# A change to a kernel

A Trainium2 kernel in raw Bass. Each change is traced through the code before it is run; then its result is given, and at the end why.

## The inputs

From the reference program:

~~~python
kernel_name = 'mk_macaron_d1_jaxref_r4_98a085'
_drawn_inputs = setup_inputs
def setup_inputs(seed: int=0):
    np.random.seed(seed)
    _w = jnp.asarray
    def _L0_attn_setup():
        import jax, jax.numpy as jnp
        import numpy as np
        B, T = (4, 512)
        D_MODEL = 256
        N_HEADS = 8
        HEAD_DIM = 64
        KV_LRANK = 64
        def _orthogonalize_per_head(w):
            chunks = w.reshape(N_HEADS, HEAD_DIM, D_MODEL)
            def ns(m):
                A = m @ m.T
                Bm = 1.5 * jnp.eye(HEAD_DIM, dtype=m.dtype) - 0.5 * A
                return Bm @ m
            return jax.vmap(ns)(chunks).reshape(w.shape)
        key = jax.random.key(seed)
        ks = jax.random.split(key, 6)
        def lin(k, out_dim, in_dim):
            bound = 1.0 / np.sqrt(in_dim)
            return jax.random.uniform(k, (out_dim, in_dim), jnp.float32, -bound, bound)
        Wq = _orthogonalize_per_head(lin(ks[0], N_HEADS * HEAD_DIM, D_MODEL))
        return {'x': jax.random.normal(ks[1], (B, T, D_MODEL), jnp.float32), 'Wq': Wq, 'Wkv_down': lin(ks[2], KV_LRANK, D_MODEL), 'Wk_up': lin(ks[3], N_HEADS * HEAD_DIM, KV_LRANK), 'Wv_up': lin(ks[4], N_HEADS * HEAD_DIM, KV_LRANK), 'Wo': lin(ks[5], D_MODEL, N_HEADS * HEAD_DIM)}
    _L0_attn_in = _L0_attn_setup()
    def _L0_ffn_setup():
        import jax, jax.numpy as jnp
        import numpy as np
        B, S, H, I, E = (2, 1024, 256, 128, 8)
        key = jax.random.key(seed)
        ks = jax.random.split(key, 5)
        scale_h = 1.0 / np.sqrt(H)
        scale_i = 1.0 / np.sqrt(I)
        return {'hidden_states': jax.random.normal(ks[0], (B, S, H), dtype=jnp.float32), 'gate_w': jax.random.normal(ks[1], (E, H), dtype=jnp.float32) * scale_h, 'w_gate': jax.random.normal(ks[2], (E, I, H), dtype=jnp.float32) * scale_h, 'w_up': jax.random.normal(ks[3], (E, I, H), dtype=jnp.float32) * scale_h, 'w_down': jax.random.normal(ks[4], (E, H, I), dtype=jnp.float32) * scale_i}
    _L0_ffn_in = _L0_ffn_setup()
    _d = {'L0_attn_x': _L0_attn_in['x'], 'L0_attn_Wq': _L0_attn_in['Wq'], 'L0_attn_Wkv_down': _L0_attn_in['Wkv_down'], 'L0_attn_Wk_up': _L0_attn_in['Wk_up'], 'L0_attn_Wv_up': _L0_attn_in['Wv_up'], 'L0_attn_Wo': _L0_attn_in['Wo'], 'L0_ffn_gate_w': _L0_ffn_in['gate_w'], 'L0_ffn_w_gate': _L0_ffn_in['w_gate'], 'L0_ffn_w_up': _L0_ffn_in['w_up'], 'L0_ffn_w_down': _L0_ffn_in['w_down']}
    _x0 = _d['L0_attn_x']
    _d['L0_attn_x'] = jax.random.normal(jax.random.fold_in(jax.random.key(seed), 1), (4, 1024, 256), dtype=_x0.dtype)
    del _x0
    return _d
def setup_inputs(seed=0):
    import zlib
    import numpy as np
    out = dict(_drawn_inputs(seed))
    spreads = {}
    factors = {'L0_attn_Wq': 3.989,
     'L0_attn_Wkv_down': 4.05,
     'L0_attn_Wk_up': 3.821,
     'L0_attn_Wv_up': 3.5,
     'L0_attn_Wo': 3.448}
    for name, (base, spread) in spreads.items():
        noise = np.random.default_rng([zlib.crc32(name.encode()), seed]).standard_normal(out[name].shape)
        drawn = base * np.exp(spread * noise) if base else spread * noise
        out[name] = jnp.asarray(drawn.astype(out[name].dtype))
    for name, factor in factors.items():
        out[name] = (out[name] * factor).astype(out[name].dtype)
    return out
~~~

## The kernel

This version passes the check below. Parts that the changes do not touch are left out, as marked.

~~~python
from contextlib import ExitStack
import concourse.bass as bass
from concourse import mybir
from concourse.alu_op_type import AluOpType as ALU
ACT = mybir.ActivationFunctionType
F32 = mybir.dt.float32
BF16 = mybir.dt.bfloat16
F32R = mybir.dt.float32r
I32 = mybir.dt.int32
AX_X = mybir.AxisListType.X
ds = bass.ds
P = 128
D = 256
DC = D // P
BATCH = 4
SEQ = 1024
TOK = BATCH * SEQ
NT = TOK // P
HEADS = 8
HD = 64
PAIRS = HEADS // 2
EXPERTS = 8
# ... lines 23 to 25 left out
HALF = 512
QT = SEQ // P
KT = SEQ // P
STEPS = 2 * KT
BLOCKS = STEPS // 2
MAXES = QT * 2
LOADS = 4
LAG = 3
# ... lines 34 to 39 left out
RING = 4
ROW_PAIRS = QT // 2
# ... lines 42 to 45 left out
XS = D + 4
SCALE_AT, SHIFT_AT, ID_AT = D, D + 1, D + 2
AHEAD = BATCH // 2 * QT
AHEAD_TILES = AHEAD + EXPERTS - 1
LATE_TILES = NT - AHEAD + EXPERTS - 1
SLOT_TILES_2 = AHEAD_TILES + LATE_TILES
SLOT_TILES = SLOT_TILES_2
# ... lines 53 to 55 left out
AHEAD_PAIRS = AHEAD // 2
EARLY_GROUPS = 5
# ... lines 58 to 71 stand in the diff
    with ExitStack() as ctx:
        def sb(name, shape, dt=F32):
            return ctx.enter_context(nc.sbuf_tensor(name, shape, dt))
        sems = {}
        def sem(name):
            if name not in sems:
                sems[name] = ctx.enter_context(nc.semaphore(name))
            return sems[name]
# ... lines 80 to 89 left out
        arena_b = sb("arena_b", [P, 8192])
# ... lines 91 to 97 left out
        keys_max_next = sb("keys_max_next", [P, SEQ], F32R)
        keys_max_now = sb("keys_max_now", [P, SEQ], F32R)
        w_qk = sb("w_qk", [P, DC, PAIRS, P])
        w_vo = sb("w_vo", [P, PAIRS, D])
        ident = sb("ident", [P, P])
        before = sb("before", [P, P])
# ... lines 104 to 112 left out
        rows_store = sb("rows_store", [P, RING, 2 * D])
# ... lines 114 to 131 left out
        q_hi, q_lo = q_split[:, :, 0, :], q_split[:, :, 1, :]
# ... lines 133 to 145 left out
        prob_sum = arena_b[:, 6144:8192].rearrange("p (b a n) -> p b a n", b=2, a=2)
        take_at = [0]
        def take(n, w):
# ... lines 149 to 155 stand in the diff
        denom = rows_store[:, 2:4, :]
        silu_g = take(2, INNER)
        hid = take(2, INNER)
        y_rows = take(RING, D)
        rows_t = take(2, D)
# ... lines 161 to 175 left out
        def rows_sent(n):
            h, m = n // AHEAD_PAIRS, n % AHEAD_PAIRS
            return sem(f"in{RING + m % RING}_f2" if h else f"stored{m % RING}_f1"), 16 * (m // RING + 1)
        def loaded_before(j):
            return len(range(AHEAD_TILES, SLOT_TILES)[(j - AHEAD_TILES) % RING::RING]) if j < RING \
                else AHEAD_PAIRS // RING
        scaled_2 = arena_b[:, 6176:7200].rearrange("p (k n) -> p k n", k=RING)
        rows_t_2 = arena_b[:, 7200:7712].rearrange("p (b n) -> p b n", b=2)
        hid_t_2 = arena_b[:, 7712:7968].rearrange("p (b n) -> p b n", b=2)
        silu_g_2 = arena_b[:, 2112:2368].rearrange("p (b n) -> p b n", b=2)
# ... lines 186 to 194 stand in the diff
        banks = [ps[i][:, j, :] for i in range(3) for j in range(2)] + [ps_o[:, :], ps_x[:, :]]
        ps_s = ps[0:2]
        ps_m = [ps[2][:, j, :] for j in range(2)]
        head_rows = [slice(a * HD, (a + 1) * HD) for a in range(2)]
        x_tiles = x_in.rearrange("b (t p) d -> p (b t) d", p=P)
        out_tiles = out.rearrange("b (t p) d -> p (b t) d", p=P)
        def x_tile(t):
            return x_res[:, ds(t * XS, D)] if not isinstance(t, int) else x_res[:, t * XS:t * XS + D]
        x_all = x_res[:, :].rearrange("p (t n) -> p t n", n=XS)
# ... lines 204 to 208 left out
        def pe_router(pe):
# ... lines 210 to 213 left out
            def turn(q):
                if q >= 2:
                    pe.wait_ge(sem("x_copied"), DC * (q - 1))
# ... lines 217 to 221 left out
            def logits_of(q0):
                pe.wait_ge(sem("x_copied"), DC * (q0 + 2))
# ... lines 224 to 228 left out
                last.then_inc(sem("logit_rows"), 1)
# ... lines 230 to 243 left out
            pe.wait_ge(sem("x_loaded2"), 16)
            turn(4)
# ... lines 246 to 253 stand in the diff
            pe_tokens(pe, 0)
            logits_of(6)
            back(1)
        def act_router(act):
            def copy_rows(n):
                act.wait_ge(sem("logit_rows"), 2 * n + 2)
                nc.scalar.activation(logit_rows[:, n, :], banks[6 + n], ACT.Copy).then_inc(sem("logit_rows_copied"), 1)
            def columns(q):
                for c in range(DC):
                    act.wait_ge(sem("x_turned"), DC * q + c + 1)
                    if q >= 4:
                        act.wait_ge(sem("logit_rows"), (q - 4) // 2 + 1)
                    nc.scalar.activation(x_cols[q % 4][:, c, :], banks[2 * (q % 2) + c], ACT.Copy) \
# ... lines 267 to 282 stand in the diff
            dve.wait_ge(sem("gate_sum"), 1)
# ... lines 284 to 288 left out
            def stats_of(g):
                dve.wait_ge(sem(f"x_loaded{g}"), 16)
                for t in range(g * NT // LOADS, (g + 1) * NT // LOADS):
                    tile_stats(t, "f1")
# ... lines 293 to 301 left out
            dve_weight_late(dve, "f1a", 0, AHEAD)
            dve_starts_late(dve, "f1a", 0, AHEAD, 0, small[:, 5, :])
            dve.wait_ge(sem("tables"), 3)
            dve_slots_late(dve, "f1a", 0, AHEAD)
# ... lines 306 to 314 stand in the diff
            link_count[0] += 1
            ins.then_inc(sem("dve_link"), 1)
            nc.vector.wait_ge(sem("dve_link"), link_count[0])
        def tile_stats(t, tag):
            nc.vector.bn_stats(stats[:, ds(t, 1), :], x_tile(t)).then_inc(sem(f"stats_{tag}"), 1)
# ... lines 320 to 322 left out
        def dve_variance(dve, tag, t0, t1):
            dve.wait_ge(sem(f"stats_{tag}"), t1)
            total, diff, var = (st[:, j, t0:t1] for j in range(3))
            half = stats[:, t0:t1, :]
            nc.vector.tensor_tensor(total, half[:, :, 1], half[:, :, 4], ALU.add)
            link(nc.vector.tensor_tensor(diff, half[:, :, 1], half[:, :, 4], ALU.subtract))
            nc.vector.tensor_tensor(var, half[:, :, 2], half[:, :, 5], ALU.add)
            link(nc.vector.tensor_tensor(diff, diff, diff, ALU.mult))
            link(nc.vector.tensor_scalar(var, var, 1.0 / D, EPS, ALU.mult, ALU.add))
            link(nc.vector.scalar_tensor_tensor(var, diff, 0.25, var, ALU.mult, ALU.add))
            nc.vector.tensor_copy(diff, var).then_inc(sem(f"var_{tag}"), 1)
# ... lines 334 to 344 left out
        def act_std(act, tag, t0=0, t1=NT, part=0):
            act.wait_ge(sem(f"var_{tag}"), part + 1)
            nc.scalar.activation(st[:, 3, t0:t1], st[:, 1, t0:t1], ACT.Sqrt).then_inc(sem(f"std_{tag}"), 1)
        def dve_logits(dve, n):
            dve.wait_ge(sem("logit_f1"), n + 1)
            half = logits[:, n * NT * EXPERTS // 2:(n + 1) * NT * EXPERTS // 2]
# ... lines 351 to 379 left out
            in_tile, ids = (scratch(SPACE["f1b" if h else "f1a"][1], n * AHEAD_TILES, AHEAD_TILES) for n in range(2))
# ... lines 381 to 383 left out
                .then_inc(sem("token_of_f1"), 1)
# ... lines 385 to 391 left out
        def scratch(bank, at, n, shape=None):
# ... lines 393 to 490 left out
                .then_inc(sem("scale_late"), 1)
            nc.vector.tensor_tensor(x_all[:, t0:t1, SHIFT_AT], weight, st[:, 5, t0:t1], ALU.mult) \
                .then_inc(sem("scale_late"), 1)
# ... lines 494 to 499 left out
            dve.wait_ge(sem("scale_late"), 2 * TURN[g])
            dve.wait_ge(sem("ranks_late"), TURN[g])
            nc.vector.tensor_copy(ranks, scratch(RANKS[g], 0, n + 1, EXPERTS)).then_inc(sem("ranks_kept_late"), 1)
            dve.wait_ge(sem("ranks_kept_late"), TURN[g])
# ... lines 504 to 530 left out
        def pe_ranks_late(pe, g, n):
            pe.wait_ge(sem("halves_made"), 2)
            pe.wait_ge(sem("one_hot_late"), 2 * TURN[g])
            hot = hot_late[:, 0:n + 1, :].rearrange("p t e -> p (t e)")
            width = (n + 1) * EXPERTS
            ranks = RANKS[g]
            nc.tensor.matmul(ranks[:, 0:width], before_h[:, :], hot, start=True, stop=True, skip_group_check=True)
            for s in range(EXPERTS, width, EXPERTS):
                last = nc.tensor.matmul(ranks[:, s:width], ones_h[:, :], hot[:, 0:width - s], start=False, stop=True,
                                        skip_group_check=True)
            last.then_inc(sem("ranks_late"), 1)
# ... lines 542 to 577 left out
        def pe_tokens(pe, h):
            pe.wait_ge(sem("hot_id_f1"), 2 * h + 2)
            for i in range(AHEAD):
                if i % QT == 0:
                    pe.wait_ge(sem("hot_lo_f1"), 2 * h + i // QT + 1)
# ... lines 583 to 585 left out
            last.then_inc(sem("tokens_f1"), 1)
        def act_hot_id(act, h):
# ... lines 588 to 603 stand in the diff
                sp.wait_ge(sem("scaled_f1"), 2 * n + 2)
                sp.dma_start(scaled_x[n // AHEAD_PAIRS][row:row + 2 * P, :].rearrange("(j p) d -> p j d", j=2),
                             rows_store[:, n % RING, :].rearrange("p (j d) -> p j d", j=2)) \
                    .then_inc(rows_sent(n)[0], 16)
        def pool_sorted_rows(pool):
            for t in range(SLOT_TILES):
                h, k = t // AHEAD_TILES, t % RING
                if t % AHEAD_TILES == 0:
                    for n in range(RING):
                        sent, count = rows_sent(h * AHEAD_PAIRS + AHEAD_PAIRS - RING + n)
                        pool.wait_ge(sent, count)
                    pool.wait_ge(sem("token_of_f1"), h + 1)
                if t >= RING:
                    pool.wait_ge(sem("in_turned"), t - RING + 1)
# ... lines 618 to 645 stand in the diff
            for t in range(TILES[tag] + LAG + 1):
                tile(t, t % RING_2, t < TILES[tag])
        def pe_experts(pe, tag):
# ... lines 649 to 690 left out
            def tile(t, k, ahead):
# ... lines 692 to 705 left out
                if in_range(t - 1):
                    turn_hidden(t - 1, (k - 1) % RING_2)
# ... lines 708 to 714 stand in the diff
                if t == TOKENS_AT:
                    pe_tokens(pe, 1)
# ... lines 717 to 721 left out
        def act_experts(act, tag):
# ... lines 723 to 725 left out
            def y_out(t, k):
                act.wait_ge(sem("down"), t + 1)
                if t >= RING:
                    sent, count = y_sent(t - RING)
                    act.wait_ge(sent, count)
# ... lines 731 to 738 left out
            def store(t, k):
                h, row = t // AHEAD_TILES, t % AHEAD_TILES * P
                act.wait_ge(sem("y_ready_f1"), t + 1)
                act.dma_start(sorted_y[h][row:row + P, :], y_rows[:, k, :]).then_inc(y_sent(t)[0], 16)
            def scale_in(t, k):
# ... lines 744 to 746 left out
                row = row_in(k)
                nc.scalar.activation(scaled_2[:, k % RING, :], row[:, 0:D], ACT.Identity,
                                     bias=row[:, SHIFT_AT:SHIFT_AT + 1],
                                     scale=row[:, SCALE_AT:SCALE_AT + 1]).then_inc(sem("scaled_f2"), 1)
            def copy_hidden(t, k):
                act.wait_ge(sem("hid_turned"), t + 1 + DONE[tag])
                if old(t, 2):
# ... lines 754 to 759 stand in the diff
                    if in_range(t - LAG):
                        y_out(t - LAG, (k - LAG) % RING)
                    if in_range(t - LAG - 1):
                        store(t - LAG - 1, (k - LAG - 1) % RING)
                    inside(t)
                else:
                    if in_range(t + 3):
                        scale_in(t + 3, (k + 3) % RING_2)
# ... lines 768 to 779 stand in the diff
                for t in range(3):
                    scale_in(t, t)
            expert_tiles(act, tag, tile)
        def dve_experts(dve, tag):
# ... lines 784 to 786 left out
            def copy_in(t, k):
# ... lines 788 to 790 left out
                nc.vector.tensor_copy(turned[:, k % 2, :], banks[k % 2][:, 0:D]).then_inc(sem("rows"), 1)
# ... lines 792 to 802 left out
            def finish_row(t, k):
                dve.wait_ge(sem("down"), t + 1 + DONE["f2"])
                row = row_in(k)[:, 0:D]
# ... lines 806 to 820 left out
            def inside(t):
# ... lines 822 to 836 left out
                elif t == TOKENS_AT + 1:
                    dve_tokens(dve, 1)
                elif t == TOKENS_AT + 2:
# ... lines 840 to 847 stand in the diff
                elif t == 3:
# ... lines 849 to 855 left out
        def pool_scatter(pool, g, t):
            pool.indirect_dma_start(sorted_x[:, :], bass.IndirectOffsetOnAxis(ap=slots[:, t:t + 1], axis=0),
                                    x_all[:, t, :], None).then_inc(sem(f"sorted_{g}"), 16)
        def pool_row_out(pool, t):
            rows, row = out.rearrange("b s d -> (b s) d"), row_in(t % RING_2)
# ... lines 861 to 864 left out
        def pool_late(pool):
            pool.wait_ge(sem("blanked"), 64)
            pool.wait_ge(sem("scale_late"), 2 * TURN["a"])
            pool.wait_ge(sem("slots_late"), TURN["a"])
            for t in range(AHEAD):
                pool_scatter(pool, "a", t)
            pool.wait_ge(sem("scale_late"), 2 * TURN["b"])
            pool.wait_ge(sem("slots_late"), TURN["b"])
# ... lines 873 to 876 left out
        def sp_sorted_rows(sp):
            sp.wait_ge(sem("sorted_a"), 16 * AHEAD)
            for t in range(SLOT_TILES_2):
# ... lines 880 to 885 left out
                if t >= RING_2:
                    sent, count = row_out(t - RING_2)
# ... lines 888 to 890 left out
            for t in range(SLOT_TILES_2 - RING_2, SLOT_TILES_2):
                sent, count = row_out(t)
                sp.wait_ge(sent, count + 16)
        def pool_gather(pool):
            for t in range(AHEAD_TILES - RING, AHEAD_TILES):
                sent, count = y_sent(t)
# ... lines 897 to 914 left out
        def dve_gathered(dve, i, k):
            t = RING * i + k
            dve.wait_ge(sem(f"gathered{k}"), 16 * i + 16)
            nc.vector.tensor_tensor(x_tile(t), rows_back[:, k, :], x_tile(t), ALU.add).then_inc(sem("ffn_added"), 1)
            dve.wait_ge(sem("ffn_added"), t + 1)
            tile_stats(t, "att")
# ... lines 921 to 923 left out
                tile_stats(t, "att")
        def pe_queries(pe, slot, c, tokens, bank):
            for d in range(DC):
                last = nc.tensor.matmul(bank, w_qk[:, d, slot, :], xn_t[:, d, ds(tokens, HALF)],
                                        start=(d == 0), stop=(d == DC - 1))
            last.then_inc(sem("q_made"), 1)
        def act_queries(act, slot, c, n, bank):
            act.wait_ge(sem("q_made"), n + 1)
            nc.scalar.activation(q_hi[:, slot, c * HALF:(c + 1) * HALF], bank, ACT.Copy).then_inc(sem("q_hi"), 1)
        def dve_queries(dve, slot, c, n, bank):
            cols = slice(c * HALF, (c + 1) * HALF)
            dve.wait_ge(sem("q_hi"), n + 1)
            nc.vector.tensor_tensor(q_lo[:, slot, cols], bank, q_hi[:, slot, cols].bitcast(F32), ALU.subtract) \
                .then_inc(sem("q_lo"), 1)
        def pe_max(pe, slot, m, keys, taken, bank):
            qt, half = m // 2, m % 2
            if taken:
                pe.wait_ge(sem("max_taken"), taken)
            for a, h in enumerate(head_rows):
                last = nc.tensor.matmul(bank[:, a, :], q_hi[h, slot, qt * P:(qt + 1) * P],
                                        keys[h, half * HALF:(half + 1) * HALF], start=True, stop=True)
            last.then_inc(sem("max_scores"), 1)
        def dve_max(dve, m, n, bank):
            dve.wait_ge(sem("max_scores"), n + 1)
            nc.vector.tensor_reduce(maxes[:, 2 * m:2 * m + 2], bank[:, :, :], AX_X, ALU.max) \
                .then_inc(sem("max_taken"), 1)
        def dve_shift(dve, n, u, c):
            dve.wait_ge(sem("max_taken"), n)
# ... lines 952 to 957 left out
        def pe_shift(pe, u, c):
            pe.wait_ge(sem("shift_made"), u + 1)
            nc.tensor.transpose(ps_x[0:QT, 0:P], top_q[:, c * QT:(c + 1) * QT], ident[:, :]) \
                .then_inc(sem("shift_turned"), 1)
# ... lines 962 to 979 left out
        def act_norm_rows(act, nb, i):
            act.wait_ge(sem("rows_turned"), ROW_PAIRS * nb + i - 1)
            for j in range(2):
                t = QT * nb + 2 * i + j
                nc.scalar.activation(row_pairs[:, i % 2, j * D:(j + 1) * D], x_tile(t), ACT.Identity,
                                     bias=st[:, 5, ds(t, 1)], scale=st[:, 4, ds(t, 1)]).then_inc(sem("rows_ready"), 1)
# ... lines 986 to 1002 left out
        def act_latents(act, nb, j, bank):
            act.wait_ge(sem("lat_made"), 2 * nb + j + 1)
            nc.scalar.activation(row_pairs[:, j, :], bank, ACT.Copy).then_inc(sem("lat_f"), 1)
            nc.scalar.activation(keys_max_next[:, j * HALF:(j + 1) * HALF], bank, ACT.Copy).then_inc(sem("lat_hi"), 1)
        def dve_keys(dve, nb, j, bank):
# ... lines 1008 to 1012 left out
            dve.wait_ge(sem("lat_hi"), n)
# ... lines 1014 to 1026 left out
        def dve_latent_rows(dve, nb, j, bank):
            dve.wait_ge(sem("lat_turned"), 2 * nb + j + 1)
            nc.vector.tensor_copy(latent_next[:, 4 * j:4 * j + 4, :],
                                  bank.rearrange("p (g n) -> p g n", g=4)[:, :, 0:HD]).then_inc(sem("lat_rows"), 1)
# ... lines 1031 to 1052 stand in the diff
            def batch(b):
                first_batch = isinstance(b, int) and b == 0
# ... lines 1055 to 1059 left out
                def max_next(p):
                    return not (last_batch and p == PAIRS - 1)
# ... lines 1062 to 1083 left out
                def values(p, s):
# ... lines 1085 to 1089 left out
                    for a, h in enumerate(head_rows):
                        src = prob_sum[:, c, a, :] if kt == 0 else prob(2 * p + c, kt)[:, a, :]
# ... lines 1092 to 1101 left out
                    pe.wait_ge(sem("q_lo"), 2 * PAIRS * b + 2 * (p + 2) + c + 1)
# ... lines 1103 to 1135 left out
                def after_values(p, d):
# ... lines 1137 to 1154 left out
                    if d == 1:
# ... lines 1156 to 1158 left out
                        if p:
                            if not last_batch and p in (1, 2):
                                pe.wait_ge(sem("lat_rows"), 2 * (b + 1) + p)
# ... lines 1162 to 1168 left out
                    if d in QUERY_BLOCKS and queries_next(p):
# ... lines 1170 to 1172 left out
                        elif p == 0 and not last_batch:
                            pe.wait_ge(sem("columns_ready"), ROW_PAIRS * (b + 2))
# ... lines 1175 to 1178 left out
                    if d == 5:
# ... lines 1180 to 1186 left out
                        if last_batch and p == ROUTE_PAIR:
                            pe.wait_ge(sem("ranks_kept_late"), TURN["a"])
                        denominators(p, 0)
                    if d == 6 and max_next(p):
                        den_copied(p, 0)
# ... lines 1192 to 1216 stand in the diff
                    if t >= 2:
                        pe.wait_ge(sem("att_added"), QT * b + t - 1)
                    else:
                        pe.wait_ge(sem("max_taken"), MAXES * PAIRS * b + MAXES * (PAIRS + (not last_batch)))
# ... lines 1221 to 1225 left out
                def late_turn(i):
                    pe.wait_ge(sem("att_added"), QT * b + 2 * i + 2)
# ... lines 1228 to 1249 left out
                pe.wait_ge(sem("att_added"), QT * b + QT)
# ... lines 1251 to 1254 left out
        def act_attention(act):
            act_std(act, "att", 0, QT)
            for i in range(ROW_PAIRS):
                act_columns(act, 0, i, banks[i])
# ... lines 1259 to 1266 stand in the diff
                sent, count = y_sent(t)
                act.wait_ge(sent, count)
            def batch(b):
                first_batch = isinstance(b, int) and b == 0
# ... lines 1271 to 1275 left out
                def max_next(p):
                    return not (last_batch and p == PAIRS - 1)
                def queries_next(p):
                    return not (last_batch and p >= PAIRS - 2)
                def exps(p, s):
# ... lines 1281 to 1293 left out
                    dst = prob_sum[:, c, :, :] if kt == 0 else prob(k, kt)
                    nc.scalar.activation(dst, ps_s[n % 2][:, :, :], ACT.Exp, scale=SCALE).then_inc(sem("exp_done"), 1)
# ... lines 1296 to 1363 left out
                if last_batch:
                    for i in range(PAIRS):
                        act.wait_ge(sem("late_turned"), i + 1)
                        nc.scalar.activation(late_cols[:, i, :, :].rearrange("p c n -> p (c n)"),
                                             ps_s[i // 2][:, i % 2, :], ACT.Copy).then_inc(sem("late_copied"), 1)
                    act_std(act, "f2", AHEAD, NT, 1)
            for b in range(BATCH):
                batch(b)
# ... lines 1372 to 1401 stand in the diff
                first_batch = isinstance(b, int) and b == 0
# ... lines 1403 to 1407 left out
                def max_next(p):
                    return not (last_batch and p == PAIRS - 1)
# ... lines 1410 to 1422 left out
                def norm_part(p, d):
# ... lines 1424 to 1427 left out
                    if d == 4 and p:
                        normalize(p - 1, 1, 0, HALF)
                    if d in (6, 7):
                        invert(p, 0, (d - 6) * HALF // 2, HALF // 2, 4 * p + 2 if d == 7 else 0)
# ... lines 1432 to 1443 stand in the diff
                        if not last_batch and p in (1, 2) and d == 1:
# ... lines 1445 to 1452 left out
                        if last_batch and p == ROUTE_PAIR:
# ... lines 1454 to 1458 left out
                            elif d == 4:
                                dve_weight_late(dve, "a", 0, AHEAD)
                                dve_starts_late(dve, "a", *run_a, small[:, 5, :])
# ... lines 1462 to 1474 stand in the diff
                    nc.vector.tensor_tensor(x, x, ps_m[t % 2][:, 0:D], ALU.add).then_inc(sem("att_added"), 1)
                    dve.wait_ge(sem("att_added"), QT * b + t + 1)
                    tile_stats(b * QT + t, "f2")
                if not first_batch and not last_batch:
# ... lines 1479 to 1493 left out
        def pool_attention(pool):
            def batch(b):
                first_batch = isinstance(b, int) and b == 0
# ... lines 1497 to 1513 left out
            for t in range(SLOT_TILES - RING, SLOT_TILES):
                sent, count = y_sent(t)
# ... lines 1516 to 1518 left out
        def sp_attention(sp):
            def batch():
                for src, dst in ((keys_next[:, :, :], keys_now[:, :, :]), (latent_next[:, :, :], latent_now[:, :, :]),
                                 (keys_max_next[:, :], keys_max_now[:, :])):
                    sp.dma_start(dst.bitcast(F32), src.bitcast(F32)).then_inc(sem("batch_ready"), 16)
            sp.wait_ge(sem("lat_rows"), 2)
# ... lines 1525 to 1552 left out
        @block.gpsimd
        def _(pool):
# ... lines 1555 to 1560 stand in the diff
            pool.memset(before[:, :], 0.0).then_inc(sem("filled"), 1)
            pool.wait_ge(sem("filled"), 3)
            mask(ident, ALU.not_equal, "masks", 1.0, ident[:, :])
            mask(before, ALU.is_ge, "masks", 1.0, before[:, :])
            pool.iota(small[:, 7, :], [[-1, EXPERTS]], base=EXPERTS, channel_multiplier=0,
                      allow_small_or_imprecise_dtypes=True).then_inc(sem("masks"), 1)
            for table, pattern, slope in ((count_p, [[1, P]], 0), (row0, [[P, SLOT_TILES_2]], 0), (my_p, [[0, 1]], 1)):
                pool.iota(table[:, :], pattern, base=0, channel_multiplier=slope,
                          allow_small_or_imprecise_dtypes=True).then_inc(sem("tables"), 1)
            pool.memset(blank[:, :], 0.0).then_inc(sem("blank"), 1)
            pool.wait_ge(sem("blank"), 1)
            pool.iota(blank[:, ID_AT:ID_AT + 1].bitcast(I32), [[0, 1]], base=NOWHERE, channel_multiplier=0) \
                .then_inc(sem("blank"), 1)
            pool.memset(x_all[:, :, D:XS], 0.0).then_inc(sem("x_tail"), 1)
            pool.wait_ge(sem("x_tail"), 1)
            pool.iota(x_all[:, :, ID_AT].bitcast(I32), [[P, NT]], base=0, channel_multiplier=1) \
# ... lines 1577 to 1598 left out
        def _(act):
# ... lines 1600 to 1607 stand in the diff
            act_router(act)
            act_experts(act, "f1")
# ... lines 1610 to 1613 left out
        def _(pe):
            pe.wait_ge(sem("consts_loaded"), 48)
            pe.wait_ge(sem("masks"), 3)
# ... lines 1617 to 1623 stand in the diff
                for i in range(PAIRS):
                    last = nc.tensor.matmul(LATE_LOGITS[QUAD * i:QUAD * (i + 1), :], gate_c[:, c, :],
                                            late_cols[:, i, c, :], start=(c == 0), stop=(c == DC - 1))
# ... lines 1627 to 1660 left out
~~~

## The check

Each version is built for the chip and then run in the instruction-level simulator with its race detector on. The run must end, and the outputs must be finite and agree with the reference within bounds. A version can fail by a data race, a semaphore race, a deadlock, NaN or inf, wrong values, a read of memory that it has not written, or a refusal by the build. The simulator fills memory that was never written with NaN and refuses most reads of bytes that still belong to an earlier tile.

## Change 1, to the kernel above

~~~diff
--- before.py
+++ after.py
@@ -58,14 +58,18 @@
 EARLY = RING * EARLY_GROUPS
 JOINED = NT // 2
 MAX_PIECES = MAXES // BLOCKS
-BACK = QT + ROW_PAIRS + 2
+FIRST_MAXES = MAXES // 2
+FIRST_QUERIES = (0, 1, 6, 0)
+EXTRA_BLOCKS = 2
 TILES = {"f1": SLOT_TILES, "f2": SLOT_TILES_2}
 DONE = {"f1": 0, "f2": SLOT_TILES}
 TURN = {"f1a": 1, "f1b": 2, "a": 3, "b": 4}
 BACK_AT = SLOT_TILES - 3
+BACK_TILES = SLOT_TILES + LAG + 1 - BACK_AT
 RANKS_AT = 1
 TOKENS_AT = 10
-FOLD_AT = 18
+FOLD_AT = 11
+ROWS_AT, ROWS_TILES = 2, 12
 QUARTERS = HALF // P
 PROBS = 4
 def build(nc, x_in, gate_t, w_gu, w_dn, w_q, w_k, w_v, w_o_t, w_kvd, out):
@@ -149,7 +153,7 @@
             a = take_at[0]
             take_at[0] += n * w
             return arena_b[:, a:a + n * w].rearrange("p (b n) -> p b n", b=n)
-        q_raw, k_raw, v_raw, o_raw = take(PAIRS, D), take(PAIRS, HD), take(PAIRS, HD), take(PAIRS, D)
+        q_raw, k_raw, v_raw, o_raw = take(PAIRS, D), take(PAIRS, P), take(PAIRS, P), take(PAIRS, D)
         rows_back = take(RING, D)
         rows_in = take(RING, D)
         x_col = rows_store[:, 0:2, :]
@@ -186,9 +190,9 @@
         hid_2 = arena_b[:, 2368:2624].rearrange("p (b n) -> p b n", b=2)
         EXPERT_ROWS = {"f1": (rows_in, rows_t, silu_g, hid, hid_t), "f2": (scaled_2, rows_t_2, silu_g_2, hid_2, hid_t_2)}
         late_cols = hot_store[:, :].rearrange("p (i c n) -> p i c n", i=PAIRS, c=DC)
-        x_cols = [arena_b[:, 2560 + n * DC * HALF:2560 + (n + 1) * DC * HALF].rearrange("p (c n) -> p c n", c=DC)
+        x_cols = [arena_b[:, 3072 + n * DC * HALF:3072 + (n + 1) * DC * HALF].rearrange("p (c n) -> p c n", c=DC)
                   for n in range(4)]
-        logit_rows = arena_b[:, 6656:6656 + 2 * HALF].rearrange("p (g n) -> p g n", g=2)
+        logit_rows = arena_b[:, 7168:7168 + 2 * HALF].rearrange("p (g n) -> p g n", g=2)
         ps = [ctx.enter_context(nc.psum_tensor(f"ps{i}", [P, 2, HALF], F32)) for i in range(3)]
         ps_o = ctx.enter_context(nc.psum_tensor("ps_o", [P, HALF], F32))
         ps_x = ctx.enter_context(nc.psum_tensor("ps_x", [P, HALF], F32))
@@ -246,8 +250,8 @@
             logits_of(2)
             turn(5)
             back(0)
+            pe_ranks_late(pe, "f1a", AHEAD)
             logits_of(4)
-            pe_ranks_late(pe, "f1a", AHEAD)
             pe.wait_ge(sem("x_loaded3"), 16)
             turn(6)
             turn(7)
@@ -267,16 +271,18 @@
                         .then_inc(sem("x_copied"), 1)
             for q in range(4):
                 columns(q)
+            act_std(act, "f1", 0, AHEAD)
             copy_rows(0)
-            act_std(act, "f1", 0, AHEAD)
             columns(4)
             columns(5)
             act_exp_top_late(act, "f1a", 0, AHEAD)
             for n in range(AHEAD_PAIRS):
-                act_scaled_pair(act, n)
+                if n == AHEAD_PAIRS - 1:
+                    act_hot_id(act, 0)
+                for j in range(2):
+                    act_scaled_row(act, 2 * n + j)
             columns(6)
             columns(7)
-            act_hot_id(act, 0)
             copy_rows(1)
             act_std(act, "f1", AHEAD, NT, 1)
         def dve_router(dve):
@@ -306,9 +312,9 @@
             dve_hot_hi(dve, 0)
             dve_hot_lo(dve, 0, 0)
             dve_hot_lo(dve, 0, 1)
-            stats_of(3)
             dve_tokens(dve, 0)
             dve_codes_early(dve, "f1", small[:, 5, :])
+            stats_of(3)
             dve_variance(dve, "f1", AHEAD, NT)
         link_count = [0]
         def link(ins):
@@ -588,16 +594,16 @@
             act.wait_ge(sem("hot_hi_f1"), h + 1)
             nc.scalar.activation(hot_id[:, h, :, 1, :], hot_hi[:, h, :, :], ACT.Copy, scale=my_p[:, 0:1]) \
                 .then_inc(sem("hot_id_f1"), 1)
-        def act_scaled_pair(act, n):
-            act.wait_ge(sem("scale_late"), 2 * (n // AHEAD_PAIRS) + 2)
-            if n >= RING:
-                sent, count = rows_sent(n - RING)
-                act.wait_ge(sent, count)
-            for j in range(2):
-                t = 2 * n + j
-                nc.scalar.activation(rows_store[:, n % RING, j * D:(j + 1) * D], x_tile(t), ACT.Identity,
-                                     bias=x_all[:, t, SHIFT_AT:SHIFT_AT + 1],
-                                     scale=x_all[:, t, SCALE_AT:SCALE_AT + 1]).then_inc(sem("scaled_f1"), 1)
+        def act_scaled_row(act, t):
+            n, j = t // 2, t % 2
+            if j == 0:
+                act.wait_ge(sem("scale_late"), 2 * (n // AHEAD_PAIRS) + 2)
+                if n >= RING:
+                    sent, count = rows_sent(n - RING)
+                    act.wait_ge(sent, count)
+            nc.scalar.activation(rows_store[:, n % RING, j * D:(j + 1) * D], x_tile(t), ACT.Identity,
+                                 bias=x_all[:, t, SHIFT_AT:SHIFT_AT + 1],
+                                 scale=x_all[:, t, SCALE_AT:SCALE_AT + 1]).then_inc(sem("scaled_f1"), 1)
         def sp_scaled_rows(sp):
             for n in range(2 * AHEAD_PAIRS):
                 row = n % AHEAD_PAIRS * 2 * P
@@ -618,28 +624,24 @@
                 pool.indirect_dma_start(rows_in[:, k, :], None, scaled_x[h][:, :],
                                         bass.IndirectOffsetOnAxis(ap=token_of[:, t:t + 1], axis=0)) \
                     .then_inc(sem(f"in{k}_f1"), 16)
-        def pe_fold(pe, n):
-            p, a = n // 2, n % 2
-            h = slice(a * HD, (a + 1) * HD)
-            if n == 0:
-                pe.wait_ge(sem("raw_loaded"), 64)
-                pe.wait_ge(sem("token_of_f1"), 2)
+        FOLDED = banks[7]
+        def pe_fold(pe, p):
+            if p == 0:
+                pe.wait_ge(sem("raw_loaded"), 96)
+                pe.wait_ge(sem("ranks_kept_late"), TURN["f1b"])
             else:
-                pe.wait_ge(sem("fold_copied"), 2 * n)
+                pe.wait_ge(sem("fold_copied"), 2 * p)
             for c in range(DC):
-                last = nc.tensor.matmul(banks[5][:, 256 * c:256 * c + HD], q_raw[h, p, c * P:(c + 1) * P],
-                                        k_raw[h, p, :], start=True, stop=True)
+                last = nc.tensor.matmul(FOLDED[:, c * P:(c + 1) * P], q_raw[:, p, c * P:(c + 1) * P],
+                                        k_raw[:, p, :], start=True, stop=True)
             last.then_inc(sem("folded"), 1)
-            nc.tensor.matmul(banks[7][h, 0:D], v_raw[h, p, :], o_raw[h, p, :],
+            nc.tensor.matmul(FOLDED[:, D:2 * D], v_raw[:, p, :], o_raw[:, p, :],
                              start=True, stop=True).then_inc(sem("folded"), 1)
-        def act_fold(act, n):
-            p, a = n // 2, n % 2
-            h = slice(a * HD, (a + 1) * HD)
-            act.wait_ge(sem("folded"), 2 * n + 1)
-            nc.scalar.activation(w_qk[:, :, p, h], banks[5].rearrange("p (c n) -> p c n", c=DC)[:, :, 0:HD],
+        def act_fold(act, p):
+            act.wait_ge(sem("folded"), 2 * p + 2)
+            nc.scalar.activation(w_qk[:, :, p, :], FOLDED[:, 0:D].rearrange("p (c n) -> p c n", c=DC),
                                  ACT.Copy).then_inc(sem("fold_copied"), 1)
-            act.wait_ge(sem("folded"), 2 * n + 2)
-            nc.scalar.activation(w_vo[h, p, :], banks[7][h, 0:D], ACT.Copy).then_inc(sem("fold_copied"), 1)
+            nc.scalar.activation(w_vo[:, p, :], FOLDED[:, D:2 * D], ACT.Copy).then_inc(sem("fold_copied"), 1)
         def old(t, n):
             return not isinstance(t, int) or t >= n
         def expert_tiles(eng, tag, tile):
@@ -708,7 +710,7 @@
                 if tag == "f1":
                     inside(t)
             def inside(t):
-                if FOLD_AT <= t < FOLD_AT + HEADS:
+                if FOLD_AT <= t < FOLD_AT + PAIRS:
                     pe_fold(pe, t - FOLD_AT)
                 if t == RANKS_AT:
                     pe_ranks_late(pe, "f1b", AHEAD)
@@ -754,6 +756,8 @@
                     act.wait_ge(sem("down"), t - 1 + DONE[tag])
                 nc.scalar.activation(hidden_t[:, k % 2, :], HID_BANK, ACT.Copy).then_inc(sem("hid_t"), 1)
             def tile(t, k, ahead):
+                if tag == "f1" and FOLD_AT < t <= FOLD_AT + PAIRS:
+                    act_fold(act, t - FOLD_AT - 1)
                 if in_range(t):
                     silu(t, k)
                 if tag == "f1":
@@ -768,12 +772,12 @@
                     if in_range(t - 1):
                         copy_hidden(t - 1, (k - 1) % RING_2)
             def inside(t):
-                if FOLD_AT < t <= FOLD_AT + HEADS:
-                    act_fold(act, t - FOLD_AT - 1)
                 if t == 1:
                     act_exp_top_late(act, "f1b", AHEAD, NT)
-                if 2 <= t < 2 + AHEAD_PAIRS:
-                    act_scaled_pair(act, AHEAD_PAIRS + t - 2)
+                if ROWS_AT <= t < ROWS_AT + ROWS_TILES:
+                    i = t - ROWS_AT
+                    for row in range(i * AHEAD // ROWS_TILES, (i + 1) * AHEAD // ROWS_TILES):
+                        act_scaled_row(act, AHEAD + row)
                 if t == TOKENS_AT - 1:
                     act_hot_id(act, 1)
             if tag == "f2":
@@ -840,8 +844,10 @@
                     dve_counts_late(dve, small[:, 5, :], small[:, 6, :])
                 elif t == TOKENS_AT + 4:
                     dve_codes_late(dve, "f1")
-                elif BACK_AT <= t:
-                    dve_gathered(dve, (t - BACK_AT) // RING, (t - BACK_AT) % RING)
+                elif t >= BACK_AT:
+                    i = t - BACK_AT
+                    for n in range(i * QT // BACK_TILES, (i + 1) * QT // BACK_TILES):
+                        dve_gathered(dve, n // RING, n % RING)
             def route_late(t):
                 if t == 1:
                     dve_counts_late(dve, small[:, 5, :], small[:, 6, :])
@@ -1031,22 +1037,44 @@
         STEP_B = PAIRS * STEPS
         SUM_B = PAIRS * 2 * (KT - 1) - 1
         NORM_B = PAIRS * 2 - 1 + QUARTERS
+        def max_pieces(first_batch, last_batch, p, d):
+            if last_batch and p == PAIRS - 1:
+                return []
+            if first_batch and p == 0 and FIRST_MAXES < MAXES:
+                left = MAXES - FIRST_MAXES
+                if d < EXTRA_BLOCKS:
+                    return [(0, FIRST_MAXES + m) for m in range(left)[d * left // EXTRA_BLOCKS:
+                                                                      (d + 1) * left // EXTRA_BLOCKS]]
+                blocks = BLOCKS - EXTRA_BLOCKS
+                at = [-(-n * MAXES // blocks) for n in range(blocks + 1)]
+                return [(1, m) for m in range(at[d - EXTRA_BLOCKS], at[d - EXTRA_BLOCKS + 1])]
+            return [(p + 1, m) for m in range(d * MAX_PIECES, (d + 1) * MAX_PIECES)]
         def pe_attention(pe):
             for i in range(ROW_PAIRS):
                 pe_turn_rows(pe, 0, i, banks[i])
             pe.wait_ge(sem("columns_ready"), ROW_PAIRS)
             for j in range(2):
                 pe_latents(pe, 0, j, banks[4 + j])
+            for n in range(2):
+                pe_queries(pe, 0, n, n * HALF, banks[FIRST_QUERIES[n]])
             for j in range(2):
                 pe_turn_latents(pe, 0, j, banks[4 + j])
-            for n in range(4):
-                pe_queries(pe, n // 2, n % 2, (n % 2) * HALF, banks[n])
-            pe.wait_ge(sem("q_lo"), 2)
-            pe.wait_ge(sem("lat_rows"), 2)
-            for m in range(MAXES):
-                pe_max(pe, 0, m, keys_max_next, max(m - 1, 0), ps[2 - 2 * (m % 2)])
+            pe.wait_ge(sem("q_hi"), 2)
+            pe.wait_ge(sem("lat_hi"), 2)
+            for m in range(FIRST_MAXES):
+                if m == 1:
+                    pe.wait_ge(sem("lat_rows"), 2)
+                if m == 2:
+                    pe_queries(pe, 1, 0, 0, banks[FIRST_QUERIES[2]])
+                if m == 4:
+                    pe.wait_ge(sem("q_lo"), 2)
+                    pe_queries(pe, 1, 1, HALF, banks[FIRST_QUERIES[3]])
                 if m == MAXES // 2:
                     pe_shift(pe, 0, 0)
+                pe_max(pe, 0, m, keys_max_next, max(m - 1, 0), ps[1 + m % 2])
+            if FIRST_MAXES == MAXES // 2:
+                pe_shift(pe, 0, 0)
+            pe.wait_ge(sem("max_taken"), FIRST_MAXES)
             pe.wait_ge(sem("q_lo"), 4)
             pe.wait_ge(sem("batch_ready"), 48)
             pe.wait_ge(sem("q_fill"), 4)
@@ -1192,25 +1220,29 @@
                         pe_shift(pe, 2 * g + 2, 0)
                 for p in range(PAIRS):
                     for d in range(BLOCKS):
-                        todo = list(range(d * MAX_PIECES, (d + 1) * MAX_PIECES)) if max_next(p) else []
-                        def piece():
-                            if todo:
-                                m = todo.pop(0)
-                                if m == 0:
-                                    pe.wait_ge(sem("q_lo"), 2 * PAIRS * b + 2 * (p + 1) + 2)
-                                pe_max(pe, (p + 1) % PAIRS, m, keys_max_next if p == PAIRS - 1 else keys_max_now,
-                                       MAXES * PAIRS * b + MAXES * (p + 1) + m, ps[2])
+                        todo = max_pieces(first_batch, last_batch, p, d)
+                        def piece(count):
+                            if len(todo) >= count:
+                                q, m = todo.pop(0)
+                                if m == 0 and q:
+                                    pe.wait_ge(sem("q_lo"), 2 * PAIRS * b + 2 * q + 2)
+                                pe_max(pe, q % PAIRS, m, keys_max_next if q == PAIRS else keys_max_now,
+                                       MAXES * PAIRS * b + MAXES * q + m, ps[2])
                         before_values(p, d)
                         if p == 0 and d == 0:
                             pe.wait_ge(sem("batch_ready"), 48 * b + 48)
                         if p or d:
                             for s in (2 * d - 2, 2 * d - 1):
                                 values(p - (d == 0), s % STEPS)
+                                if s == 2 * d - 2:
+                                    piece(4)
                         after_values(p, d)
-                        piece()
+                        piece(2)
                         scores(p, 2 * d)
+                        piece(2)
                         scores(p, 2 * d + 1)
-                        piece()
+                        while todo:
+                            piece(1)
                 for s in (STEPS - 2, STEPS - 1):
                     values(PAIRS - 1, s)
                 def project(t):
@@ -1259,8 +1291,9 @@
             for j in range(2):
                 act_latents(act, 0, j, banks[4 + j])
             for n in range(4):
-                act_queries(act, n // 2, n % 2, n, banks[n])
-            act_std(act, "att", QT, JOINED, 1)
+                act_queries(act, n // 2, n % 2, n, banks[FIRST_QUERIES[n]])
+                if n == 1:
+                    act_std(act, "att", QT, JOINED, 1)
             act_shift(act, 0, 0)
             act.wait_ge(sem("row_scale_att"), 2)
             for t in range(SLOT_TILES - RING, SLOT_TILES):
@@ -1372,30 +1405,27 @@
         def dve_attention(dve):
             def gathered(t):
                 dve_gathered(dve, t // RING, t % RING)
-            for t in range(SLOT_TILES + LAG + 1 - BACK_AT, QT):
-                gathered(t)
             dve_stats(dve, "att", 0, QT)
             for i in range(ROW_PAIRS):
                 dve_norm_rows(dve, 0, i)
                 gathered(QT + i)
+            for t in range(QT + ROW_PAIRS, JOINED):
+                gathered(t)
+            dve_variance(dve, "att", QT, JOINED)
             for j in range(2):
                 dve_keys(dve, 0, j, banks[4 + j])
-                gathered(QT + ROW_PAIRS + j)
+            def queries(n):
+                dve_queries(dve, n // 2, n % 2, n, banks[FIRST_QUERIES[n]])
+            queries(0)
+            queries(1)
             for j in range(2):
                 dve_latent_rows(dve, 0, j, banks[4 + j])
-            def queries(n):
-                dve_queries(dve, n // 2, n % 2, n, banks[n])
-            for t in range(BACK, JOINED):
-                gathered(t)
-            queries(0)
-            queries(1)
-            dve_variance(dve, "att", QT, JOINED)
-            for m in range(MAXES):
-                dve_max(dve, m, m, ps[2 - 2 * (m % 2)])
+            for m in range(FIRST_MAXES):
+                dve_max(dve, m, m, ps[1 + m % 2])
                 if m == 1:
                     dve_scale(dve, "att", QT, JOINED, 1)
-                if m in (3, 6):
-                    queries(m // 3 + 1)
+                if m in (3, 5):
+                    queries(2 + (m - 3) // 2)
                 if m == MAXES // 2 - 1:
                     dve_shift(dve, MAXES // 2, 0, 0)
             def batch(b):
@@ -1432,12 +1462,14 @@
                 for p in range(PAIRS):
                     g = PAIRS * b + p
                     for d in range(BLOCKS):
-                        todo = list(range(d * MAX_PIECES, (d + 1) * MAX_PIECES)) if max_next(p) else []
+                        todo = max_pieces(first_batch, last_batch, p, d)
+                        half = (len(todo) + 1) // 2
                         def pieces(n):
-                            for m in todo[:n]:
-                                dve_max(dve, m, MAXES * PAIRS * b + MAXES * (p + 1) + m, ps[2])
+                            for q, m in todo[:n]:
+                                dve_max(dve, m, MAXES * PAIRS * b + MAXES * q + m, ps[2])
                             del todo[:n]
-                        if d == 0:
+                        late_shift = first_batch and p == 0 and FIRST_MAXES < MAXES
+                        if d == (EXTRA_BLOCKS if late_shift else 0):
                             dve_shift(dve, MAXES * (g + 1), 2 * g + 1, 1)
                         if d == 5 and max_next(p):
                             dve_shift(dve, MAXES * (g + 1) + MAXES // 2, 2 * g + 2, 0)
@@ -1462,13 +1494,13 @@
                                 dve_slots_late(dve, "a", 0, AHEAD)
                             elif d == 6:
                                 dve_codes_early(dve, "f2", small[:, 5, :])
-                        pieces(1)
+                        pieces(half)
                         if not last_batch and p in (1, 2) and d == 0:
                             dve_keys(dve, b + 1, p - 1, ps_x[:, :])
                         if d in QUERY_BLOCKS and queries_next(p):
                             c = QUERY_BLOCKS.index(d)
                             dve_queries(dve, (p + 2) % PAIRS, c, 2 * PAIRS * b + 2 * (p + 2) + c, ps_x[:, :])
-                        pieces(1)
+                        pieces(half)
                 def add_projected(t):
                     dve.wait_ge(sem("projected"), QT * b + t + 1)
                     x = x_tile(b * QT + t)
@@ -1555,6 +1587,8 @@
             def mask(dst, compare, name, fill, base):
                 pool.affine_select(out=base, in_=base, pattern=[[-1, P]], compare_op=compare, fill=fill,
                                    base=0, channel_multiplier=1).then_inc(sem(name), 1)
+            for raw in (k_raw, v_raw):
+                pool.memset(raw[:, :, :], 0.0).then_inc(sem("raw_zeroed"), 1)
             pool.memset(gate_c[:, :, :], 0.0).then_inc(sem("gate_zeroed"), 1)
             pool.memset(ones[:, :], 1.0).then_inc(sem("filled"), 1)
             pool.memset(ident[:, :], 0.0).then_inc(sem("filled"), 1)
@@ -1600,8 +1634,12 @@
             act.dma_start(gate_w[:, :, :], gate_t).then_inc(sem("consts_loaded"), 16)
             for half in range(2):
                 act.dma_start(kvd[:, :, half * HD:(half + 1) * HD], w_kvd).then_inc(sem("consts_loaded"), 16)
-            for dst, src in ((q_raw, w_q), (k_raw, w_k), (v_raw, w_v), (o_raw, w_o_t)):
+            for dst, src in ((q_raw, w_q), (o_raw, w_o_t)):
                 act.dma_start(dst, src).then_inc(sem("raw_loaded"), 16)
+            act.wait_ge(sem("raw_zeroed"), 2)
+            for dst, src in ((k_raw, w_k), (v_raw, w_v)):
+                for h in head_rows:
+                    act.dma_start(dst[h, :, h], src[h, :, :]).then_inc(sem("raw_loaded"), 16)
             act.wait_ge(sem("masks"), 3)
             for half, table in ((ones_h, ones), (before_h, before)):
                 nc.scalar.activation(half[:, :], table[:, :], ACT.Copy).then_inc(sem("halves_made"), 1)
@@ -1617,7 +1655,7 @@
             pe_router(pe)
             pe_experts(pe, "f1")
             pe.wait_ge(sem("y_ready_f1"), SLOT_TILES)
-            pe.wait_ge(sem("fold_copied"), 4 * PAIRS)
+            pe.wait_ge(sem("fold_copied"), 2 * PAIRS)
             pe_attention(pe)
             pe.wait_ge(sem("late_copied"), PAIRS)
             for c in range(DC):
~~~

### Trace

1. The diff in order.
- Constants: `FIRST_MAXES` 8, `EXTRA_BLOCKS` 2, `FOLD_AT` 11, `ROWS_AT/ROWS_TILES` 2/12, `BACK_TILES` 46+3+1-43 = 7.
- `k_raw`, `v_raw` widen to 128 columns. `x_cols` and `logit_rows` move by 512.
- Router: PE ranks go before `logits_of(4)`, ACT std before `copy_rows(0)`, `act_hot_id` before the last pair. DVE `stats_of(3)` goes later.
- Scaled rows go one by one through `rows_store`.
- Fold: four full-pair steps in `banks[7]`, with new waits, and ACT's part at the tile start.
- DVE spreads eight gathers over seven tiles.
- Attention prologue: queries in banks 0, 1, 6, 0, eight maxes on `ps[1]`/`ps[2]`, the rest in batch 0.
- Pool memsets, six raw DMAs, `fold_copied` at 8.

2. Arena columns. The raws take 1024+512+512+1024 = 3072. Then `rows_back` is 3072:4096, `rows_in` 4096:5120, `silu_g` and `hid` end at 5632, `y_rows` is 5632:6656, and `rows_t` ends at 7168. `x_cols` is 3072:7168 and `logit_rows` 7168:8192, ending exactly on the arena. Does `y_rows` now meet `prob_sum` at 6144? It does, where it formerly ended there. ACT runs `sent, count = y_sent(t)` and `act.wait_ge(sent, count)` for tiles 42..45 before any batch writes `prob_sum`, so the last store DMAs have landed. Other attention views of the arena are left out.

3. Are the zero blocks written before the loads? Pool's two memsets raise `raw_zeroed` to 2, and ACT waits for 2 before `dst[h, :, h]`. That destination is [64, 4, 64], matching `src[h, :, :]`. `raw_loaded` ends at (2+4)*16 = 96, the value PE awaits.

4. Fold arithmetic. `q_raw[:, p, ...]` contracts 128 rows against block-diagonal `k_raw[:, p, :]`. Output columns 0..63 collect only head 0's rows and 64..127 only head 1's. Columns 0:256 reshape to (c, n), as `w_qk[:, :, p, :]` needs. The value product fills 256:512 with head-major rows, equal to the old two halves. Three `start=True` matmuls share one bank; the Trainium skill's PSUM page says a start clears bits and not data, and none of these accumulates further, so earlier columns survive.

5. Fold ordering. PE at t=11 folds p=0. ACT copies it at the start of tile 12, awaiting `folded` 2. PE at t=12 awaits `fold_copied` 2. Can ACT reach tile 12? Its tile 11 needs only PE products issued before or during PE's tile work, not the fold at t=12. The last: p=3 at PE t=14, ACT t=15, count 8 against `2 * PAIRS`. Was the removed `token_of_f1` wait needed? It went with `banks[5]`; `ranks_kept_late` 2 covers the rank reader of the second half. The bank assignments in `RANKS` and `SPACE` are left out, so a token or scratch user of `banks[7]` cannot be settled.

6. Router order. PE now awaits `one_hot_late` 2 before `logits_of(4)`. ACT's `columns(4)` and `columns(5)` need `logit_rows` 1 and turns 4 and 5, all issued earlier. `copy_rows(0)` needs logits 0 and 2, also earlier. Thus no printed wait returns to `logits_of(4)`. ACT's moved std awaits `var_f1` 1; DVE's exact order there is left out. `act_hot_id(0)` awaits `hot_hi_f1` 1, which DVE produces before `dve_tokens`; `pe_tokens` gets its ids sooner. `dve_tokens` awaits PE, whose turns 6 and 7 need `x_copied` 10 and 12, reached by columns 4 and 5. `stats_of(3)` still precedes the variance that awaits 32 statistics.

7. Row pacing. `i*16//12` gives 0,1,2,4,5,6,8,9,10,12,13,14,16, so rows 16..31 appear once. An even row takes the slot wait, and its odd partner follows on the same queue. Row 16 has n=8, awaits `scale_late` 4 and `rows_sent(4)`, 32 on `stored0_f1`. SP awaits 2n+2 as before. ACT is done at t=13, before the gather of tile 23 is needed by the late tiles.

8. Gathers. `i*8//7` gives 0,1,2,3,4,5,6,8: tiles 0..7, the last trip adding 6 and 7. Attention then does 8..11 and 12..15, and `dve_variance(..., QT, JOINED)` follows all sixteen.

9. Prologue banks. Queries 0 and 1 use banks 0 and 1 after `columns_ready` 4. Max 0 uses banks 2 and 3, also released there. Max 1 enters banks 4 and 5 only after `lat_rows` 2. Query 2 uses bank 6 before m=2. Query 3 reuses bank 0 after `q_lo` 2, so both readers of its first contents are finished. DVE reaches `queries(2)` after m=3 and `queries(3)` after m=5, each issued by PE earlier. ACT's std after n=1 awaits the second variance, issued by DVE before the keys, so no cycle. For m=2 the argument is 1, releasing `ps[1]`; for m=7 it is 6, releasing `ps[2]`. The final wait of 8 and `q_lo` 4 free `ps[0:2]` for scores.

10. Deferred maxes. d=0 gives pair 0's m=8..11, d=1 m=12..15. Boundaries 0,3,6,8,11,14,16 give pair 1's pieces over d=2..7. PE waits 8+k for pair 0 and 16+m for pair 1; DVE's n is identical. `keys_max_now` is present after `batch_ready` 48. With 4 items PE issues all, DVE splits 2+2; with 3, 2+1; with 2, 1+1. At d=5 the shift awaits 24, and d=2..4 supplied eight maxes. The total remains 80.

11. Does the postponed second shift block anyone? DVE makes it at d=2 after 16 maxes. PE issues the sixteenth at the end of d=1, so a PE or ACT use at d=2 or later has no cycle. An unconditional use at d=0 or d=1 would hang. Those calls are in left-out lines; second-half scores plausibly begin at d=4, which leaves room. Nothing printed places them too early.

12. Forecast. The printed sizes, counts and bank releases close. The riskiest new access is max 1 into banks 4 and 5, closed by `pe.wait_ge(sem("lat_rows"), 2)`. What remains open is the hidden position of the second shift (a hang) and hidden users of `banks[7]` (a race). Neither is shown to fail, so a pass is the likelier result.

Verdict before the run: it passes the check (chance of passing: 69 in 100).

### Result

The version passed the check. It also gave the right result on a Trainium2 chip.

## Why change 1 passed

A near version failed with a data race:

~~~text
RaceCondition: Serialization hazard (Pool instruction with Q7 core 4 writing SBUF partitions 64-79 then Pool instruction with Q7 core 0 writing SBUF partitions 64-79): the earlier instruction is Pool instruction #15 and engine Pool is only synchronized with Pool instructions through #8 when the current instruction issues; two Q7 cores both reading, or both writing, the same 16 SBUF partitions at the same time can corrupt data and hang the Pool engine (seen on trn2 hardware). Make the Pool engine wait for the earlier instruction's completion before it issues the current one.
Earlier instruction:
[cut]
~~~

From that version to this one:

~~~diff
--- before.py
+++ after.py
@@ -629,5 +629,4 @@
             if p == 0:
                 pe.wait_ge(sem("raw_loaded"), 96)
-                pe.wait_ge(sem("raw_zeroed"), 4)
                 pe.wait_ge(sem("ranks_kept_late"), TURN["f1b"])
             else:
@@ -1589,4 +1588,6 @@
                 pool.affine_select(out=base, in_=base, pattern=[[-1, P]], compare_op=compare, fill=fill,
                                    base=0, channel_multiplier=1).then_inc(sem(name), 1)
+            for raw in (k_raw, v_raw):
+                pool.memset(raw[:, :, :], 0.0).then_inc(sem("raw_zeroed"), 1)
             pool.memset(gate_c[:, :, :], 0.0).then_inc(sem("gate_zeroed"), 1)
             pool.memset(ones[:, :], 1.0).then_inc(sem("filled"), 1)
@@ -1601,7 +1602,4 @@
                 pool.iota(table[:, :], pattern, base=0, channel_multiplier=slope,
                           allow_small_or_imprecise_dtypes=True).then_inc(sem("tables"), 1)
-            for raw in (k_raw, v_raw):
-                for a in range(2):
-                    pool.memset(raw[head_rows[a], :, head_rows[1 - a]], 0.0).then_inc(sem("raw_zeroed"), 1)
             pool.memset(blank[:, :], 0.0).then_inc(sem("blank"), 1)
             pool.wait_ge(sem("blank"), 1)
@@ -1639,4 +1637,5 @@
             for dst, src in ((q_raw, w_q), (o_raw, w_o_t)):
                 act.dma_start(dst, src).then_inc(sem("raw_loaded"), 16)
+            act.wait_ge(sem("raw_zeroed"), 2)
             for dst, src in ((k_raw, w_k), (v_raw, w_v)):
                 for h in head_rows:
~~~

The easiest place to break was the zeroing of `k_raw` and `v_raw` on Pool. The near version cleared only the off-diagonal blocks, with `pool.memset(raw[head_rows[a], :, head_rows[1 - a]], 0.0)`. For `a = 1` the operand starts at partition 64, and Q7 cores are counted from the operand's start, so core 0 writes partitions 64-79. An earlier full-height Pool instruction has core 4 writing those partitions. The message gives that earlier instruction as #15, with Pool synchronized only through #8. It is likely one of the table iotas just before, since the cut message does not name the pair.

The rule comes from the message: two Q7 cores must not write the same 16 partitions at once, even at different bytes. The Trainium skill's GPSIMD page adds that consecutive Pool instructions are no barrier between cores.

This version writes `pool.memset(raw[:, :, :], 0.0)`. Its operand covers 128 partitions from 0, so each core keeps its own 16 in these memsets and in the full-height Pool instructions printed around them.

The full memset also covers the diagonal blocks that the DMAs fill. `act.wait_ge(sem("raw_zeroed"), 2)` before those loads orders them. PE's wait for `raw_loaded` 96 then covers both zeros and data, so its own `raw_zeroed` wait could go.

The trace in hindsight. The forecast was right. Step 3 decided the part that touches the new memsets: two increments of `raw_zeroed`, ACT's wait for 2, and (2+4)*16 = 96. It checked only zeros against loads, though. No step asked which Q7 core writes which partitions, the hazard that stopped the near version. Step 2 rested on a left-out value of `INNER`. Step 5 left the users of `banks[7]` open, and step 11 guessed that second-half scores "plausibly begin at d=4". The passing run showed neither a race on `banks[7]` nor a hang from the later shift, and the chip run gave the right result.

To carry over. When a change adds Pool compute instructions, compare the start partition of each operand with those of earlier Pool instructions not yet waited for. If a full-height memset replaces partial ones, check that the loads into the same bytes wait for it.
